# A change to a kernel

A Trainium2 kernel in raw Bass. Each change is traced through the code before it is run; then its result is given, and at the end why.

## The inputs

From the reference program:

~~~python
kernel_name = 'mk_prb_d2_jaxref_r8_a70e6d'
~~~

The reference program's inputs, by name, type and shape:

~~~text
L0_attn_x: float32 [16, 512, 128]
L0_attn_norm_w: float32 [128]
L0_attn_Wq: float32 [128, 128]
L0_attn_Wk: float32 [128, 64]
L0_attn_Wv: float32 [128, 64]
L0_attn_Wo: float32 [128, 128]
L0_attn_gate: float32 []
L0_attn_log_temperature: float32 []
L0_ffn_Wr: float32 [128, 16]
L0_ffn_br: float32 [16]
L0_ffn_W1: float32 [16, 128, 256]
L0_ffn_b1: float32 [16, 256]
L0_ffn_W2: float32 [16, 256, 128]
L0_ffn_b2: float32 [16, 128]
L1_attn_w_q: float32 [128, 128]
L1_attn_w_k: float32 [128, 32]
L1_attn_w_v: float32 [128, 32]
L1_attn_w_o: float32 [128, 128]
L1_attn_g: float32 [128]
L1_ffn_router_w: float32 [8, 128]
L1_ffn_gate_w: float32 [8, 352, 128]
L1_ffn_up_w: float32 [8, 352, 128]
L1_ffn_down_w: float32 [8, 128, 352]
~~~

## The kernel

This version passes the check below. Parts that the changes do not touch are left out, as marked.

~~~python
from contextlib import ExitStack
import numpy as np
import concourse.bass as bass
from concourse import mybir
F32 = mybir.dt.float32
BF16 = mybir.dt.bfloat16
U32 = mybir.dt.uint32
ALU = mybir.AluOpType
ACT = mybir.ActivationFunctionType
AX = mybir.AxisListType.X
P = 128
D = 128
NB, L = 16, 512
T = NB * L
NT = L // P
EPS_LN = 1e-5
H0, KV0, DH0 = 4, 2, 32
E0, F0 = 16, 256
QKV0 = D + 2 * KV0 * DH0
PRJ0 = QKV0 + E0
# ... lines 21 to 26 left out
GRP = 2 * P
REG = T + GRP
# ... lines 29 to 31 left out
    def __init__(self, eng, sem, per, passed_count=None):
        self.eng, self.sem, self.per, self.passed = eng, sem, per, passed_count
    def at(self, b):
        self.base, self.n = b * self.per, 0
    def link(self, ins):
        self.n += 1
        ins.then_inc(self.sem, 1)
        self.eng.wait_ge(self.sem, self.base + self.n)
    def link_apart(self, ins):
        self.n += 1
        ins.then_inc(self.sem, 1)
        self.eng.wait_ge(self.sem, self.base + self.n)
        passed(self.eng, self.passed)
    def end(self):
        assert self.n == self.per, (self.sem, self.n, self.per)
def passed(eng, count):
    eng.sem_inc(count, 1)
# ... lines 49 to 59 left out
    def sb(name, shape, dt=F32):
        return ctx.enter_context(nc.sbuf_tensor(name, shape, dt))
    def ps(name, shape, dt=F32):
        return ctx.enter_context(nc.psum_tensor(name, shape, dt))
    def sem(name):
        s = ctx.enter_context(nc.semaphore(name))
        taken.append(s.num)
        return s
    return sb, ps, sem
def setup(nc, k, i):
    with ExitStack() as ctx:
        sb, ps, sem = allocators(nc, ctx)
# ... lines 72 to 78 left out
        with nc.Block() as block:
            @block.sync
            def _(sp):
# ... lines 82 to 88 left out
                sp.dma_start(k.br0[:], i["br0"]).then_inc(loaded, 16)
# ... lines 90 to 109 left out
            def _(dve):
# ... lines 111 to 113 left out
                nc.vector.tensor_copy(k.w0[:, QKV0:PRJ0], w0[:, QKV0:PRJ0])
# ... lines 115 to 118 left out
                nc.vector.tensor_scalar(k.run0[:], k.iota[:, 0:E0], float(REG), None, ALU.mult)
                nc.vector.tensor_scalar(k.run1[:], k.iota[:, 0:E1], float(REG), None, ALU.mult)
                dve.wait_ge(act_made, 1)
# ... lines 122 to 127 stand in the diff
        x = sb("a_x", [P, 2, NT, D])
        xn = sb("a_xn", [P, 2, NT, D])
        xs = sb("a_xs", [P, 2, NT, D])
        stats = sb("a_stats", [P, NT, 6])
# ... lines 132 to 138 stand in the diff
        sq = sb("a_sq", [P, NT * (H0 + KV0), DH0])
        ss = sb("a_ss", [P, NT, H0 + KV0])
        ftmp = sb("a_ftmp", [P, 3, NT, H0 + KV0])
        fac = sb("a_fac", [P, NT, H0 + KV0])
        qn = sb("a_qn", [P, NT, D])
        kn = sb("a_kn", [P, NT, D])
        v = sb("a_v", [P, 2, NT, KV0 * DH0])
        qT = sb("a_qT", [P, 2, L])
        kz = sb("a_kz", [P, 2, H0, L])
        pt = sb("a_pt", [P, 2, H0, L])
# ... lines 149 to 151 left out
        lg = sb("a_lg", [P, NT, E0])
        mx8 = sb("a_mx8", [P, NT, 8])
        ix8 = sb("a_ix8", [P, NT, 8], U32)
        ixf = sb("a_ixf", [P, NT, 2])
# ... lines 156 to 158 left out
        ohp = sb("a_ohp", [P, 2, NT, E0])
        slotf = sb("a_slotf", [P, 2, NT])
        dl = sb("a_dl", [P, NT])
        el = sb("a_el", [P, NT])
        ep = sb("a_ep", [P, NT])
        meta = sb("a_meta", [P, 2, 4 * NT], U32)
        ps_t = ps("a_ps_t", [P, L])
        ps_p = ps("a_ps_p", [P, L])
        ps_s = ps("a_ps_s", [P, 2, 2, L])
# ... lines 168 to 170 left out
        x_in = [sem(f"a_x_in{p}") for p in range(2)]
        x_used, stats_ready, rstd_ready, xn_ready = sem("a_x_used"), sem("a_stats"), sem("a_rstd_r"), sem("a_xn_r")
        xT_ps, xT_sb, proj_ps, prj_sb, sq_ready = sem("a_xT_ps"), sem("a_xT_sb"), sem("a_proj"), sem("a_prj_sb"), sem("a_sq_r")
        ss_ready, fac_ready, qkv_ready = sem("a_ss_r"), sem("a_fac_r"), sem("a_qkv_r")
        qT_ps, qT_sb, kT_ps, kT_sb = sem("a_qT_ps"), sem("a_qT_sb"), sem("a_kT_ps"), sem("a_kT_sb")
        oh_ready, rank_ps, rank_used, dl_ready, el_ready, meta_ready = (
            sem("a_oh_r"), sem("a_rank"), sem("a_rank_u"), sem("a_dl_r"), sem("a_el_r"), sem("a_meta_r"))
        scattered = k.scattered0
        meta_out = [sem(f"a_meta_out{p}") for p in range(2)]
# ... lines 180 to 186 stand in the diff
                nc.vector.memset(kz[:], 0.0).then_inc(x_used, 2)
                nc.vector.memset(ss[:], 0.0)
                nc.vector.memset(mv[:], 0.0).then_inc(exp_done, 2)
                nc.vector.memset(stats[:], 0.0).then_inc(pv_tile, 2 * NT)
                nc.vector.memset(rs[:], 0.0).then_inc(wo_used, 2)
# ... lines 192 to 244 stand in the diff
                    nc.vector.tensor_tensor(qn[:].rearrange("p t (h d) -> p t h d", h=H0),
                                            prj[:, :, 0:D].rearrange("p t (h d) -> p t h d", h=H0),
                                            fac[:, :, 0:H0].unsqueeze(3).to_broadcast([P, NT, H0, DH0]), ALU.mult)
                    for r in range(H0 // KV0):
                        nc.vector.tensor_tensor(kn[:].rearrange("p t (g r d) -> p t g r d", g=KV0, d=DH0)[:, :, :, r, :],
# ... lines 250 to 547 stand in the diff
        self.scattered0, self.gathered1, self.scattered1 = ([sem(f"{n}{p}") for p in range(2)] for n in ("scat0_", "gath1_", "scat1_"))
        self.gathered2 = [sem(f"gath2_{q}") for q in range(4)]
        self.passed_dve, self.passed_pool, self.passed_sp = (sem(f"passed_{e}") for e in ("dve", "pool", "sp"))
# ... lines 551 to 553 left out
        self.ones_f = sb("ones_f", [P, DH0])
        self.zeros = sb("zeros", [P, GRP // P * D])
        self.mhalf = sb("mhalf", [P, 32])
# ... lines 557 to 564 left out
        self.br0 = sb("br0", [P, E0])
# ... lines 566 to 568 left out
def group_table(nc, k, run, n_exp, n_grp, n_slots, xs_d, meta_d, name):
    spare = n_exp * REG
    steps = T // GRP
    with ExitStack() as ctx:
        sb, ps, sem = allocators(nc, ctx)
# ... lines 574 to 580 left out
        before = sb(name + "_before", [P, n_exp])
# ... lines 582 to 588 left out
        meta = sb(name + "_meta", [P, NB, mcols], U32)
        slot = sb(name + "_slot", [P, NB, n_slots])
        first = sb(name + "_first", [P, n_exp])
        shift = sb(name + "_shift", [P, n_exp])
# ... lines 593 to 595 left out
        meta_in, meta_out, meta_new = sem(name + "_meta_in"), sem(name + "_meta_out"), sem(name + "_meta_new")
# ... lines 597 to 653 left out
def expert_ffn(nc, k, layer, xs_d, ys_d, w_d, name):
# ... lines 655 to 659 left out
    NBUF = 4
    rows = n_exp * REG
    with ExitStack() as ctx:
        sb, ps, sem = allocators(nc, ctx)
        x = sb(name + "_x", [P, NBUF, GT, D])
        w = sb(name + "_w", [P, NBUF, wcols])
        xT = sb(name + "_xT", [P, 2, GRP])
# ... lines 667 to 672 left out
        x_in = [sem(f"{name}_x_in{n}") for n in range(NBUF)]
        w_in = [sem(f"{name}_w_in{n}") for n in range(NBUF)]
        y_out = [sem(f"{name}_y_out{n}") for n in range(NBUF)]
        xT_ps, xT_sb, h_ps, g_sb, h_sb, y_ps, y_sb = (sem(f"{name}_{n}") for n in ("xT_ps", "xT_sb", "h_ps", "g_sb", "h_sb", "y_ps", "y_sb"))
        with nc.Block() as block:
            @block.sync
            def _(sp):
                def load(j, i, q):
                    row = sp.value_load(k.table[0:1, bass.ds(j, 1), 0], min_val=0, max_val=rows)
                    wrow = sp.value_load(k.table[0:1, bass.ds(j, 1), 1], min_val=0, max_val=(n_exp - 1) * P)
                    if not (isinstance(i, int) and i == 0):
                        sp.wait_ge(y_sb, j - NBUF + 1)
                    sp.dma_start(x[:, q], xs_d[bass.ds(row, GRP), :].rearrange("(t p) d -> p t d", p=P)).then_inc(x_in[q], 16)
                    sp.dma_start(w[:, q], w_d[bass.ds(wrow, P), :]).then_inc(w_in[q], 16)
                def store(j, i, q):
                    sp.wait_ge(y_sb, j + 1)
                    sp.dma_start(ys_d[bass.ds(j * GRP, GRP), :].rearrange("(t p) d -> p t d", p=P), y[:, q]).then_inc(y_out[q], 16)
# ... lines 690 to 771 left out
            def _(dve):
                def rows_of(j, i, q):
# ... lines 774 to 776 left out
                    nc.vector.tensor_copy(xT[:, q % 2, :], ps_x[q % 2][:, 0:GRP]).then_inc(xT_sb, 1)
# ... lines 778 to 786 left out
                def down(j, i, q):
# ... lines 788 to 792 left out
                    else:
                        b2 = w[:, q, wcols - D:wcols].unsqueeze(1).to_broadcast([P, GT, D])
                        dve.wait_ge(w_in[q], 16 * (i + 1))
                        nc.vector.tensor_tensor(y[:, q], src, b2, ALU.add).then_inc(y_sb, 1)
                pipeline(dve, rows_of, up, down)
TERMS = 9
SROW = TERMS * DH1
# ... lines 800 to 807 stand in the diff
        sb, ps, sem = allocators(nc, ctx)
        xb = sb("c_xb", [P, 2, NT, D])
# ... lines 810 to 814 left out
        xn = sb("c_xn", [P, 2, NT, D])
        stats = sb("c_stats", [P, NT, 6])
        mv = sb("c_mv", [P, NT, 2])
        tmp4 = sb("c_tmp4", [P, 3, NT])
        rstd = sb("c_rstd", [P, NT])
        r2 = sb("c_r2", [P, 2, NT])
        xnT = sb("c_xnT", [P, L])
        prj = sb("c_prj", [P, NT, PRJ1])
# ... lines 823 to 840 left out
        pt = sb("c_pt", [P, 2, HL, L])
# ... lines 842 to 848 left out
        ix8 = sb("c_ix8", [P, NT, 8], U32)
        ixf = sb("c_ixf", [P, NT])
# ... lines 851 to 853 left out
        ohp = sb("c_ohp", [P, NT, E1])
        slotf = sb("c_slotf", [P, NT])
# ... lines 856 to 862 left out
        gathered, scattered = k.gathered1, k.scattered1
# ... lines 864 to 866 left out
        (comb_done, stats_ready, rstd_ready, xn_ready, xr_ready, xT_ps, xT_sb, proj_ps, prj_sb, qk_ready, v_ready,
         kT_ps, kT_sb, kr_ready, km_ready, kl_ready, kb_ready, qT_ps, qT_sb, qr_ready, qm_ready, ql_ready) = sems(
            "comb", "stats_r", "rstd_r", "xn_r", "xr_r", "xT_ps", "xT_sb", "proj", "prj_sb", "qk_r", "v_r",
            "kT_ps", "kT_sb", "kr_r", "km_r", "kl_r", "kb_r", "qT_ps", "qT_sb", "qr_r", "qm_r", "ql_r")
        (mx_ps, mx_done, mt_ps, sh_ready, s_ps, exp_done, pv, ov_sb, ot_ps, ot_sb, sT_ps, sT_sb, wo_ps, wo_sb,
         sx_ready, oh_ready, rank_ps, rank_used, slot_ready, const_in) = sems(
            "mx_ps", "mx_done", "mt_ps", "sh_r", "s_ps", "exp", "pv", "ov_sb", "ot_ps", "ot_sb", "sT_ps", "sT_sb",
            "wo_ps", "wo_sb", "sx_r", "oh_r", "rank_ps", "rank_u", "slot_r", "const")
        dve_pro, dve_ln, dve_sh, dve_ot, pool_ln, made = sems("dve_pro", "dve_ln", "dve_sh", "dve_ot", "pool_ln", "made")
        with nc.Block() as block:
# ... lines 877 to 890 left out
            def _(sp):
                sp.dma_start(rf[:], rf_d.rearrange("(t p) d -> p t d", p=P)).then_inc(const_in, 16)
# ... lines 893 to 909 stand in the diff
                def load(i, o):
                    b, h, p = batch(i, o)
                    if not (isinstance(b, int) and b < 2):
                        sp.wait_ge(comb_done, b - 1)
                        passed(sp, k.passed_sp)
                    sp.dma_start(xb[:, p], base_d[bass.ds(b * L, L), :].rearrange("(t p) d -> p t d", p=P)).then_inc(base_in[p], 16)
                    sp.dma_start(mt[:, p], meta_d[bass.ds(b * P, P), :]).then_inc(meta_in[p], 16)
                def k_stack(i, o):
# ... lines 918 to 927 left out
                    for dst in (kmx, kex):
                        for a in range(3):
                            sp.dma_start(dst[3 * DH1 * a:3 * DH1 * (a + 1), p], kb[:]).then_inc(k_in[p], 16)
# ... lines 931 to 936 left out
                def shift(i, o, g):
                    b, h, p = batch(i, o)
                    sp.wait_ge(sh_ready, 4 * b + g + 1)
                    passed(sp, k.passed_sp)
                    for n in range(2):
                        sp.dma_start(qst[SROW + n:SROW + n + 1, p, HL * g:HL * (g + 1), :],
                                     shb[:, g % 2, n, :]).then_inc(sh_in[g % 2], 16)
                def store_slots(i, o):
                    b, h, p = batch(i, o)
                    sp.wait_ge(slot_ready, b + 1)
                    passed(sp, k.passed_sp)
                    sp.dma_start(meta2_d[bass.ds(b * P, P), :], sl[:, p]).then_inc(meta2_out[p], 16)
                def store_base(i, o):
                    b, h, p = batch(i, o)
                    sp.wait_ge(wo_sb, b + 1)
                    passed(sp, k.passed_sp)
# ... lines 953 to 970 stand in the diff
                load(0, 0)
                load(0, 1)
                load(0, 2)
                k_stack(0, 0)
                q_stack(0, 0)
                store_slots(0, 0)
                shift(0, 0, 0)
                bodies(sp, body)
# ... lines 979 to 983 left out
            def _(pool):
                def gather(i, o):
# ... lines 986 to 990 left out
                    for n in range(2 * NT):
                        nc.gpsimd.indirect_dma_start(
                            gy[:, p, n, :], None, ys_d,
                            bass.IndirectOffsetOnAxis(ap=mt[:, p, n:n + 1], axis=0)).then_inc(gathered[p], 16)
                def combine(ln, i, o):
# ... lines 996 to 1004 left out
                    nc.gpsimd.tensor_tensor(x1[:, p], gsum[:], xb[:, p], ALU.add).then_inc(comb_done, 1)
                def norms(ln, i, o):
# ... lines 1007 to 1114 left out
                def xT_copy(i, o):
                    b, h, p = batch(i, o)
                    act.wait_ge(xT_ps, b + 1)
                    act.wait_ge(proj_ps, 2 * b)
                    nc.scalar.activation(xnT[:], ps_j[:], ACT.Copy).then_inc(xT_sb, 1)
# ... lines 1120 to 1211 left out
                def output(i, o):
                    b, h, p = batch(i, o)
                    dve.wait_ge(wo_ps, b + 1)
                    dve.wait_ge(sx_ready, b + 1)
                    dve.wait_ge(base2_out[p], 16 * h)
                    nc.vector.tensor_tensor(bs[:, p].rearrange("p t d -> p (t d)"), ps_j[:],
                                            sx[:].rearrange("p t d -> p (t d)"), ALU.add).then_inc(wo_sb, 1)
# ... lines 1219 to 1396 left out
                def x_rows(free, i, o):
                    b, h, p = batch(i, o)
                    pe.wait_ge(*free)
                    pe.wait_ge(xn_ready, b + 1)
                    transposes(lambda t: xn[:, p, t, :], xT_ps)
                    return xT_sb, b + 1
# ... lines 1403 to 1411 left out
                def k_columns(free, i, o):
                    b, h, p = batch(i, o)
                    pe.wait_ge(*free)
                    pe.wait_ge(qk_ready, b + 1)
                    transposes(lambda t: qk[:, t, P:2 * P], kT_ps)
                    return kT_sb, b + 1
                def q_columns(free, i, o):
                    b, h, p = batch(i, o)
                    pe.wait_ge(*free)
                    pe.wait_ge(qk_ready, b + 1)
                    transposes(lambda t: qk[:, t, 0:P], qT_ps)
                    return qT_sb, b + 1
# ... lines 1424 to 1516 left out
def output_rows(nc, k, ys2_d, base2_d, meta2_d, out_d):
    NBUF = 4
    with ExitStack() as ctx:
        sb, ps, sem = allocators(nc, ctx)
# ... lines 1521 to 1530 left out
                def load(b, i, q):
                    if not isinstance(i, int):
                        sp.wait_ge(added, b - NBUF + 1)
                        passed(sp, k.passed_sp)
                    sp.dma_start(sl[:, q], meta2_d[bass.ds(b * P, P), :]).then_inc(slot_in[q], 16)
                    sp.dma_start(xb[:, q], base2_d[bass.ds(b * L, L), :].rearrange("(t p) d -> p t d", p=P)).then_inc(base_in[q], 16)
# ... lines 1537 to 1573 left out
    meta = dram("meta", [NB * P, 4 * NT], U32)
# ... lines 1575 to 1636 left out
~~~

## The check

Each version is built for the chip and then run in the instruction-level simulator with its race detector on. The run must end, and the outputs must be finite and agree with the reference within bounds. A version can fail by a data race, a semaphore race, a deadlock, NaN or inf, wrong values, a read of memory that it has not written, or a refusal by the build. The simulator fills memory that was never written with NaN and refuses most reads of bytes that still belong to an earlier tile.

## Change 1, to the kernel above

~~~diff
--- before.py
+++ after.py
@@ -122,6 +122,19 @@
                 nc.vector.tensor_scalar(k.temp[:, 2:3], k.temp[:, 1:2], -1.0, 80.0, ALU.mult, ALU.add).then_inc(dve_made, 1)
                 dve.wait_ge(dve_made, 2)
                 nc.vector.tensor_scalar(k.temp[:, 3:4], k.temp[:, 2:3], 0.0, None, ALU.min)
+def batch(i, o):
+    return 2 * i + o, i + o // 2, o % 2
+def bodies(eng, body):
+    for o in range(3):
+        body(0, o)
+    with eng.Fori(1, 6) as i:
+        body(i, 1)
+        body(i, 2)
+    for o in range(13, NB):
+        body(0, o)
+def flags(i, o):
+    static = isinstance(i, int)
+    return (not (static and o == 0), *(not (static and o >= NB - n) for n in (1, 2, 3)))
 def layer0_attention(nc, k, x_d, base_d, meta_d, xs_d):
     with ExitStack() as ctx:
         sb, ps, sem = allocators(nc, ctx)
@@ -132,7 +145,7 @@
         mv = sb("a_mv", [P, NT, 2])
         tmp4 = sb("a_tmp4", [P, 3, NT])
         rstd = sb("a_rstd", [P, NT])
-        r2 = sb("a_r2", [P, NT])
+        r2 = sb("a_r2", [P, 2, NT])
         r2sq = sb("a_r2sq", [P, NT])
         xnT = sb("a_xnT", [P, L])
         prj = sb("a_prj", [P, NT, PRJ0])
@@ -180,7 +193,7 @@
         s_ps, exp_done, masked, pv_tile = sem("a_s_ps"), sem("a_exp"), sem("a_masked"), sem("a_pvt")
         norm_done, wo_ps, wo_used = sem("a_norm"), sem("a_wo_ps"), sem("a_wo_used")
         base_out = [sem(f"a_base_out{p}") for p in range(2)]
-        dve_pro, dve_main, pool_pro, act_seed = sem("a_dve_pro"), sem("a_dve_main"), sem("a_pool_pro"), sem("a_seed")
+        dve_ln, dve_qkv, dve_main, pool_ln, pool_fac = (sem(f"a_{n}") for n in ("dve_ln", "dve_qkv", "dve_main", "pool_ln", "pool_fac"))
         with nc.Block() as block:
             @block.vector
             def _(dve):
@@ -192,53 +205,75 @@
         with nc.Block() as block:
             @block.sync
             def _(sp):
-                def load(b, i, p):
+                def load(i, o):
+                    b, h, p = batch(i, o)
                     sp.wait_ge(x_used, b + 1)
                     passed(sp, k.passed_sp)
                     sp.dma_start(x[:, p], x_d[bass.ds(b * L, L), :].rearrange("(t p) d -> p t d", p=P)).then_inc(x_in[p], 16)
-                def store(b, i, p):
+                def store_meta(i, o):
+                    b, h, p = batch(i, o)
                     sp.wait_ge(meta_ready, b + 1)
                     passed(sp, k.passed_sp)
                     sp.dma_start(meta_d[bass.ds(b * P, P), :], meta[:, p]).then_inc(meta_out[p], 16)
+                def store_base(i, o):
+                    b, h, p = batch(i, o)
                     sp.wait_ge(wo_used, b + 3)
                     passed(sp, k.passed_sp)
                     sp.dma_start(base_d[bass.ds(b * L, L), :].rearrange("(t p) d -> p t d", p=P), bs[:, p]).then_inc(base_out[p], 16)
-                load(0, 0, 0)
-                load(1, 0, 1)
-                with sp.Fori(0, NB // 2 - 1) as i:
-                    for p in range(2):
-                        load(2 * i + p + 2, i + 1, p)
-                        store(2 * i + p, i, p)
-                for p in range(2):
-                    store(NB - 2 + p, NB // 2 - 1, p)
+                def body(i, o):
+                    prev, nxt, nxt2, nxt3 = flags(i, o)
+                    if prev:
+                        store_base(i, o - 1)
+                    if nxt3:
+                        load(i, o + 3)
+                    if nxt:
+                        store_meta(i, o + 1)
+                for o in range(3):
+                    load(0, o)
+                store_meta(0, 0)
+                bodies(sp, body)
+                store_base(0, NB - 1)
                 for p in range(2):
                     sp.wait_ge(meta_out[p], 16 * (NB // 2))
                     sp.wait_ge(base_out[p], 16 * (NB // 2))
             @block.vector
             def _(dve):
-                pro = Chain(dve, dve_pro, PRO_DVE_A, k.passed_dve)
-                main = Chain(dve, dve_main, 1, k.passed_dve)
-                def prologue(b, i, p):
-                    pro.at(b)
-                    dve.wait_ge(x_in[p], 16 * (i + 1))
+                ln = Chain(dve, dve_ln, 1, k.passed_dve)
+                heads = Chain(dve, dve_qkv, PRO_DVE_A, k.passed_dve)
+                main = Chain(dve, dve_main, 1)
+                def statistics(i, o):
+                    b, h, p = batch(i, o)
+                    ln.at(b)
+                    dve.wait_ge(x_in[p], 16 * (h + 1))
                     dve.wait_ge(rstd_ready, b)
                     for t in range(NT):
                         last = nc.vector.bn_stats(stats[:, t, :], x[:, p, t, :])
-                    pro.link_apart(last)
+                    ln.link_apart(last)
                     for t in range(NT):
                         last = nc.vector.bn_aggr(mv[:, t, :], stats[:, t, :])
                     last.then_inc(stats_ready, 1)
+                    ln.end()
+                def normal_rows(i, o):
+                    b, h, p = batch(i, o)
                     dve.wait_ge(rstd_ready, b + 1)
-                    dve.wait_ge(scattered[p], 16 * 2 * NT * i)
+                    dve.wait_ge(scattered[p], 16 * 2 * NT * h)
                     for t in range(NT):
                         last = nc.vector.tensor_scalar(xn[:, p, t, :], x[:, p, t, :], mv[:, t, 0:1], rstd[:, t:t + 1],
                                                        ALU.subtract, ALU.mult)
                     last.then_inc(xn_ready, 1)
+                def keep_sum(i, o):
+                    b, h, p = batch(i, o)
                     dve.wait_ge(xn_ready, b + 1)
                     dve.wait_ge(wo_used, b + 1)
                     nc.vector.scalar_tensor_tensor(xs[:, p], xn[:, p], 2.0, x[:, p], ALU.mult, ALU.add).then_inc(x_used, 1)
+                def square_sums(i, o):
+                    b, h, p = batch(i, o)
                     dve.wait_ge(sq_ready, b + 1)
+                    dve.wait_ge(fac_ready, b)
                     nc.vector.tensor_reduce(ss[:].rearrange("p t h -> p (t h)"), sq[:], AX, ALU.add).then_inc(ss_ready, 1)
+                def heads_rows(i, o):
+                    b, h, p = batch(i, o)
+                    heads.at(b)
                     dve.wait_ge(fac_ready, b + 1)
                     dve.wait_ge(kT_ps, b)
                     dve.wait_ge(pv_tile, NT * (b + 1))
@@ -250,298 +285,362 @@
                                                 prj[:, :, D:D + KV0 * DH0].rearrange("p t (h d) -> p t h d", h=KV0),
                                                 fac[:, :, H0:H0 + KV0].unsqueeze(3).to_broadcast([P, NT, KV0, DH0]), ALU.mult)
                     nc.vector.tensor_tensor(v[:, p], prj[:, :, D + KV0 * DH0:QKV0],
-                                            r2[:].unsqueeze(2).to_broadcast([P, NT, KV0 * DH0]), ALU.mult).then_inc(qkv_ready, 1)
-                    pro.link_apart(nc.vector.tensor_tensor(lg[:], prj[:, :, QKV0:PRJ0],
-                                                     k.br0[:].unsqueeze(1).to_broadcast([P, NT, E0]), ALU.add))
+                                            r2[:, p].unsqueeze(2).to_broadcast([P, NT, KV0 * DH0]), ALU.mult).then_inc(qkv_ready, 1)
+                def choose(i, o):
+                    b, h, p = batch(i, o)
+                    heads.link_apart(nc.vector.tensor_tensor(lg[:], prj[:, :, QKV0:PRJ0],
+                                                             k.br0[:].unsqueeze(1).to_broadcast([P, NT, E0]), ALU.add))
                     for t in range(NT):
                         last = nc.vector.max(mx8[:, t, :], lg[:, t, :])
-                    pro.link_apart(last)
+                    heads.link_apart(last)
                     for t in range(NT):
                         last = nc.vector.max_index(ix8[:, t, :], mx8[:, t, :], lg[:, t, :])
                     dve.wait_ge(el_ready, b)
                     nc.vector.tensor_tensor(dl[:], mx8[:, :, 1], mx8[:, :, 0], ALU.subtract).then_inc(dl_ready, 1)
                     dve.wait_ge(dl_ready, b + 1)
-                    pro.link(nc.vector.tensor_copy(ixf[:], ix8[:, :, 0:2]))
+                    heads.link(nc.vector.tensor_copy(ixf[:], ix8[:, :, 0:2]))
                     for c in range(2):
                         last = nc.vector.tensor_tensor(oh[:, c], k.iota[:, 0:E0].unsqueeze(1).to_broadcast([P, NT, E0]),
                                                        ixf[:, :, c].unsqueeze(2).to_broadcast([P, NT, E0]), ALU.is_equal)
-                    pro.link(last)
+                    heads.link(last)
                     nc.vector.tensor_tensor(ohb[:], oh[:, 0], oh[:, 1], ALU.add).then_inc(oh_ready, 1)
+                def kz_rows(i, o):
+                    b, h, p = batch(i, o)
+                    dve.wait_ge(kT_ps, b + 1)
+                    for head in range(H0):
+                        r = slice(head * DH0, (head + 1) * DH0)
+                        last = nc.vector.tensor_copy(kz[r, p, head, :], ps_t[r, :])
+                    last.then_inc(kT_sb, 1)
+                def slots(i, o):
+                    b, h, p = batch(i, o)
                     dve.wait_ge(rank_ps, b + 1)
                     for t in range(NT):
                         nc.vector.tensor_tensor(pos[:, t], ps_p[:, RT + t * E0:RT + (t + 1) * E0], k.run0[:], ALU.add)
                         last = nc.vector.tensor_tensor(k.run0[:], ps_p[:, RT + (NT + t) * E0:RT + (NT + t + 1) * E0],
                                                        k.run0[:], ALU.add)
                         if t < NT - 1:
-                            pro.link(last)
+                            heads.link(last)
                     last.then_inc(rank_used, 1)
                     dve.wait_ge(rank_used, b + 1)
                     for c in range(2):
                         last = nc.vector.tensor_tensor(ohp[:, c], oh[:, c], pos[:], ALU.mult)
-                    pro.link(last)
-                    pro.link(nc.vector.tensor_reduce(slotf[:].rearrange("p c t -> p (c t)"),
-                                                     ohp[:].rearrange("p c t e -> p (c t) e"), AX, ALU.add))
+                    heads.link(last)
+                    heads.link(nc.vector.tensor_reduce(slotf[:].rearrange("p c t -> p (c t)"),
+                                                       ohp[:].rearrange("p c t e -> p (c t) e"), AX, ALU.add))
                     dve.wait_ge(el_ready, b + 1)
-                    dve.wait_ge(meta_out[p], 16 * i)
-                    pro.link(nc.vector.tensor_scalar(ep[:], el[:], 1.0, None, ALU.add))
+                    dve.wait_ge(meta_out[p], 16 * h)
+                    dve.wait_ge(scattered[p], 16 * 2 * NT * h)
+                    heads.link(nc.vector.tensor_scalar(ep[:], el[:], 1.0, None, ALU.add))
                     wts = meta[:, p].bitcast(F32)
-                    pro.link(nc.vector.reciprocal(wts[:, 2 * NT:3 * NT], ep[:]))
+                    heads.link(nc.vector.reciprocal(wts[:, 2 * NT:3 * NT], ep[:]))
                     nc.vector.tensor_tensor(wts[:, 3 * NT:4 * NT], el[:], wts[:, 2 * NT:3 * NT], ALU.mult)
                     nc.vector.tensor_copy(meta[:, p, 0:2 * NT], slotf[:].rearrange("p c t -> p (c t)")).then_inc(meta_ready, 1)
-                    dve.wait_ge(kT_ps, b + 1)
-                    for h in range(H0):
-                        r = slice(h * DH0, (h + 1) * DH0)
-                        last = nc.vector.tensor_copy(kz[r, p, h, :], ps_t[r, :])
-                    last.then_inc(kT_sb, 1)
-                    pro.end()
-                def finish(b, i, p):
+                    heads.end()
+                def normalise(i, o):
+                    b, h, p = batch(i, o)
                     main.at(b)
                     dve.wait_ge(pv_tile, NT * (b + 3))
                     main.link(nc.vector.reciprocal(rs[:], ps_d[:]))
                     dve.wait_ge(wo_ps, b)
                     nc.vector.tensor_tensor(attnT[:], ps_v[:], rs[:], ALU.mult).then_inc(norm_done, 1)
+                    main.end()
+                def add_output(i, o):
+                    b, h, p = batch(i, o)
                     dve.wait_ge(wo_ps, b + 1)
-                    dve.wait_ge(base_out[p], 16 * i)
+                    dve.wait_ge(base_out[p], 16 * h)
                     nc.vector.scalar_tensor_tensor(bs[:, p].rearrange("p t d -> p (t d)"), ps_t[:], k.gate[:, 0:1],
                                                    xs[:, p].rearrange("p t d -> p (t d)"), ALU.mult, ALU.add).then_inc(wo_used, 1)
-                    main.end()
-                prologue(0, 0, 0)
-                with dve.Fori(0, NB // 2 - 1) as i:
-                    prologue(2 * i + 1, i, 1)
-                    finish(2 * i, i, 0)
-                    prologue(2 * i + 2, i + 1, 0)
-                    finish(2 * i + 1, i, 1)
-                prologue(NB - 1, NB // 2 - 1, 1)
-                finish(NB - 2, NB // 2 - 1, 0)
-                finish(NB - 1, NB // 2 - 1, 1)
+                def body(i, o):
+                    prev, nxt, nxt2, nxt3 = flags(i, o)
+                    if prev:
+                        normalise(i, o - 1)
+                    if nxt2:
+                        statistics(i, o + 2)
+                    if prev:
+                        add_output(i, o - 1)
+                    if nxt:
+                        heads_rows(i, o + 1)
+                        choose(i, o + 1)
+                        kz_rows(i, o + 1)
+                        keep_sum(i, o + 1)
+                    if nxt2:
+                        normal_rows(i, o + 2)
+                    if nxt:
+                        slots(i, o + 1)
+                    if nxt2:
+                        square_sums(i, o + 2)
+                statistics(0, 0)
+                normal_rows(0, 0)
+                square_sums(0, 0)
+                heads_rows(0, 0)
+                choose(0, 0)
+                kz_rows(0, 0)
+                keep_sum(0, 0)
+                statistics(0, 1)
+                normal_rows(0, 1)
+                slots(0, 0)
+                square_sums(0, 1)
+                bodies(dve, body)
+                normalise(0, NB - 1)
+                add_output(0, NB - 1)
             @block.gpsimd
             def _(pool):
-                pro = Chain(pool, pool_pro, PRO_POOL_A, k.passed_pool)
-                def norms(b, i, p):
-                    pro.at(b)
+                ln = Chain(pool, pool_ln, 6, k.passed_pool)
+                fc = Chain(pool, pool_fac, 3, k.passed_pool)
+                def norms(i, o):
+                    b, h, p = batch(i, o)
+                    ln.at(b)
                     pool.wait_ge(stats_ready, b + 1)
                     pool.wait_ge(xn_ready, b)
-                    pool.wait_ge(qkv_ready, b)
+                    pool.wait_ge(fac_ready, b)
+                    if not (isinstance(b, int) and b < 2):
+                        pool.wait_ge(qkv_ready, b - 1)
                     passed(pool, k.passed_pool)
-                    pro.link(nc.gpsimd.tensor_scalar(tmp4[:, 0], mv[:, :, 1], EPS_LN, None, ALU.add))
-                    pro.link(nc.gpsimd.tensor_tensor(rstd[:], tmp4[:, 0], k.mhalf[:, 0:NT], ALU.pow))
-                    pro.link(nc.gpsimd.tensor_tensor(tmp4[:, 1], rstd[:], rstd[:], ALU.mult))
-                    pro.link_apart(nc.gpsimd.tensor_tensor(tmp4[:, 2], tmp4[:, 1], mv[:, :, 1], ALU.mult))
-                    pro.link(nc.gpsimd.tensor_scalar(tmp4[:, 0], tmp4[:, 2], 1e-6, None, ALU.add))
-                    pro.link(nc.gpsimd.tensor_tensor(r2[:], tmp4[:, 0], k.mhalf[:, 0:NT], ALU.pow))
-                    nc.gpsimd.tensor_tensor(r2sq[:], r2[:], r2[:], ALU.mult).then_inc(rstd_ready, 1)
-                def factors(b, i, p):
+                    ln.link(nc.gpsimd.tensor_scalar(tmp4[:, 0], mv[:, :, 1], EPS_LN, None, ALU.add))
+                    ln.link(nc.gpsimd.tensor_tensor(rstd[:], tmp4[:, 0], k.mhalf[:, 0:NT], ALU.pow))
+                    ln.link(nc.gpsimd.tensor_tensor(tmp4[:, 1], rstd[:], rstd[:], ALU.mult))
+                    ln.link_apart(nc.gpsimd.tensor_tensor(tmp4[:, 2], tmp4[:, 1], mv[:, :, 1], ALU.mult))
+                    ln.link(nc.gpsimd.tensor_scalar(tmp4[:, 0], tmp4[:, 2], 1e-6, None, ALU.add))
+                    ln.link(nc.gpsimd.tensor_tensor(r2[:, p], tmp4[:, 0], k.mhalf[:, 0:NT], ALU.pow))
+                    nc.gpsimd.tensor_tensor(r2sq[:], r2[:, p], r2[:, p], ALU.mult).then_inc(rstd_ready, 1)
+                    ln.end()
+                def factors(i, o):
+                    b, h, p = batch(i, o)
+                    fc.at(b)
                     pool.wait_ge(ss_ready, b + 1)
                     pool.wait_ge(rstd_ready, b + 1)
+                    pool.wait_ge(qkv_ready, b)
                     bc = r2sq[:].unsqueeze(2).to_broadcast([P, NT, H0 + KV0])
-                    pro.link_apart(nc.gpsimd.tensor_tensor(ftmp[:, 0], ss[:], bc, ALU.mult))
-                    pro.link(nc.gpsimd.tensor_scalar(ftmp[:, 1], ftmp[:, 0], 1e-24, None, ALU.max))
-                    pro.link(nc.gpsimd.tensor_tensor(ftmp[:, 2].rearrange("p t h -> p (t h)"),
-                                                     ftmp[:, 1].rearrange("p t h -> p (t h)"),
-                                                     k.mhalf[:, 0:NT * (H0 + KV0)], ALU.pow))
-                    nc.gpsimd.tensor_tensor(fac[:], ftmp[:, 2], r2[:].unsqueeze(2).to_broadcast([P, NT, H0 + KV0]),
+                    fc.link_apart(nc.gpsimd.tensor_tensor(ftmp[:, 0], ss[:], bc, ALU.mult))
+                    fc.link(nc.gpsimd.tensor_scalar(ftmp[:, 1], ftmp[:, 0], 1e-24, None, ALU.max))
+                    fc.link(nc.gpsimd.tensor_tensor(ftmp[:, 2].rearrange("p t h -> p (t h)"),
+                                                    ftmp[:, 1].rearrange("p t h -> p (t h)"),
+                                                    k.mhalf[:, 0:NT * (H0 + KV0)], ALU.pow))
+                    nc.gpsimd.tensor_tensor(fac[:], ftmp[:, 2], r2[:, p].unsqueeze(2).to_broadcast([P, NT, H0 + KV0]),
                                             ALU.mult).then_inc(fac_ready, 1)
-                    pro.end()
-                def scatter(b, i, p):
-                    pool.wait_ge(meta_ready, b + 1)
-                    passed(pool, k.passed_pool)
-                    for c in range(2):
-                        for t in range(NT):
-                            nc.gpsimd.indirect_dma_start(
-                                xs_d, bass.IndirectOffsetOnAxis(ap=meta[:, p, c * NT + t:c * NT + t + 1], axis=0),
-                                xn[:, p, t, :], None).then_inc(scattered[p], 16)
-                def mask(b, u):
+                    fc.end()
+                def scatter(i, o, c):
+                    b, h, p = batch(i, o)
+                    if c == 0:
+                        pool.wait_ge(meta_ready, b + 1)
+                        passed(pool, k.passed_pool)
+                    for t in range(NT):
+                        nc.gpsimd.indirect_dma_start(
+                            xs_d, bass.IndirectOffsetOnAxis(ap=meta[:, p, c * NT + t:c * NT + t + 1], axis=0),
+                            xn[:, p, t, :], None).then_inc(scattered[p], 16)
+                def mask(i, o, u):
+                    b, h, p = batch(i, o)
                     kt, pr = u // 2, u % 2
                     pool.wait_ge(exp_done, 8 * b + u + 3)
                     passed(pool, k.passed_pool)
                     blk = pt[:, kt % 2, 2 * pr:2 * pr + 2, 0:P]
                     nc.gpsimd.affine_select(out=blk, in_=blk, compare_op=ALU.is_ge, fill=0.0, base=0,
                                             pattern=[[0, 2], [1, P]], channel_multiplier=-1).then_inc(masked, 1)
-                def body(b, bn, i_n, p_n):
-                    norms(bn, i_n, p_n)
-                    for u in range(6):
-                        mask(b, u)
-                    factors(bn, i_n, p_n)
-                    mask(b, 6)
-                    mask(b, 7)
-                    scatter(bn, i_n, p_n)
-                norms(0, 0, 0)
-                factors(0, 0, 0)
+                def body(i, o):
+                    prev, nxt, nxt2, nxt3 = flags(i, o)
+                    if nxt:
+                        factors(i, o + 1)
+                    for u in range(3):
+                        mask(i, o, u)
+                    if nxt2:
+                        norms(i, o + 2)
+                    for u in range(3, 6):
+                        mask(i, o, u)
+                    if nxt:
+                        scatter(i, o + 1, 0)
+                    mask(i, o, 6)
+                    mask(i, o, 7)
+                    if nxt:
+                        scatter(i, o + 1, 1)
+                norms(0, 0)
+                factors(0, 0)
+                norms(0, 1)
                 scatter(0, 0, 0)
-                with pool.Fori(0, NB // 2 - 1) as i:
-                    body(2 * i, 2 * i + 1, i, 1)
-                    body(2 * i + 1, 2 * i + 2, i + 1, 0)
-                body(NB - 2, NB - 1, NB // 2 - 1, 1)
-                for u in range(8):
-                    mask(NB - 1, u)
+                scatter(0, 0, 1)
+                bodies(pool, body)
                 for p in range(2):
                     pool.wait_ge(scattered[p], 16 * 2 * NT * (NB // 2))
             @block.scalar
             def _(act):
-                def xT_copy(b):
+                def xT_copy(i, o):
+                    b, h, p = batch(i, o)
                     act.wait_ge(xT_ps, b + 1)
                     act.wait_ge(proj_ps, NT * b)
                     nc.scalar.activation(xnT[:], ps_t[:], ACT.Copy).then_inc(xT_sb, 1)
-                def prj_copy(b, t):
+                def prj_copy(i, o, t):
+                    b, h, p = batch(i, o)
                     act.wait_ge(proj_ps, NT * b + t + 1)
                     if t == 0:
                         act.wait_ge(qkv_ready, b)
                         act.wait_ge(oh_ready, b)
                     nc.scalar.activation(prj[:, t, :], ps_p[:, 0:PRJ0], ACT.Copy).then_inc(prj_sb, 1)
-                def squares(b):
+                def squares(i, o):
+                    b, h, p = batch(i, o)
                     act.wait_ge(prj_sb, NT * (b + 1))
                     act.wait_ge(ss_ready, b)
                     nc.scalar.activation(sq[:].rearrange("p (t h) d -> p t (h d)", t=NT), prj[:, :, 0:D + KV0 * DH0],
                                          ACT.Square).then_inc(sq_ready, 1)
-                def qT_copy(b, p):
+                def qT_copy(i, o):
+                    b, h, p = batch(i, o)
                     act.wait_ge(qT_ps, b + 1)
                     act.wait_ge(pv_tile, NT * (b + 1))
                     nc.scalar.activation(qT[:, p, :], ps_t[:], ACT.Copy).then_inc(qT_sb, 1)
-                def odds(b):
+                def odds(i, o):
+                    b, h, p = batch(i, o)
                     act.wait_ge(dl_ready, b + 1)
                     act.wait_ge(meta_ready, b)
                     nc.scalar.activation(el[:], dl[:], ACT.Exp).then_inc(el_ready, 1)
-                def exps(b, u):
+                def exps(i, o, u):
+                    b, h, p = batch(i, o)
                     kt, pr = u // 2, u % 2
                     n = L - kt * P
                     act.wait_ge(s_ps, 8 * b + u + 1)
                     act.wait_ge(pv_tile, NT * (b + 1) + kt + 3)
                     nc.scalar.activation(pt[:, kt % 2, 2 * pr:2 * pr + 2, 0:n], ps_s[:, u % 2, :, 0:n], ACT.Exp,
                                          bias=k.temp[:, 3:4], scale=k.temp[:, 1:2]).then_inc(exp_done, 1)
-                def body(b, bn, pn):
-                    exps(b, 0)
-                    exps(b, 1)
-                    xT_copy(bn)
-                    exps(b, 2)
-                    prj_copy(bn, 0)
-                    exps(b, 3)
-                    prj_copy(bn, 1)
-                    exps(b, 4)
-                    prj_copy(bn, 2)
-                    exps(b, 5)
-                    prj_copy(bn, 3)
-                    squares(bn)
-                    exps(b, 6)
-                    exps(b, 7)
-                    qT_copy(bn, pn)
-                    odds(bn)
-                xT_copy(0)
-                for t in range(NT):
-                    prj_copy(0, t)
-                squares(0)
+                def body(i, o):
+                    prev, nxt, nxt2, nxt3 = flags(i, o)
+                    for u in range(4):
+                        exps(i, o, u)
+                    if nxt:
+                        qT_copy(i, o + 1)
+                    exps(i, o, 4)
+                    if nxt:
+                        odds(i, o + 1)
+                    exps(i, o, 5)
+                    if nxt2:
+                        xT_copy(i, o + 2)
+                    exps(i, o, 6)
+                    if nxt2:
+                        prj_copy(i, o + 2, 0)
+                    exps(i, o, 7)
+                    if nxt2:
+                        for t in range(1, NT):
+                            prj_copy(i, o + 2, t)
+                        squares(i, o + 2)
+                def rows(o):
+                    xT_copy(0, o)
+                    for t in range(NT):
+                        prj_copy(0, o, t)
+                    squares(0, o)
+                rows(0)
+                odds(0, 0)
                 qT_copy(0, 0)
-                odds(0)
-                with act.Fori(0, NB // 2 - 1) as i:
-                    body(2 * i, 2 * i + 1, 1)
-                    body(2 * i + 1, 2 * i + 2, 0)
-                body(NB - 2, NB - 1, 1)
-                for u in range(8):
-                    exps(NB - 1, u)
+                rows(1)
+                bodies(act, body)
             @block.tensor
             def _(pe):
                 def transposes(src, done):
                     for t in range(NT):
                         last = nc.tensor.transpose(ps_t[:, t * P:(t + 1) * P], src[:, t, :], k.ident[:])
                     last.then_inc(done, 1)
-                def xT(b, p):
+                def x_rows(i, o):
+                    b, h, p = batch(i, o)
                     pe.wait_ge(xn_ready, b + 1)
-                    pe.wait_ge(wo_used, b + 1)
+                    pe.wait_ge(kT_sb, b)
                     transposes(xn[:, p], xT_ps)
-                def project(b, t):
+                def project(i, o, t):
+                    b, h, p = batch(i, o)
                     pe.wait_ge(xT_sb, b + 1)
                     pe.wait_ge(prj_sb, NT * b + t)
+                    if t == 0:
+                        pe.wait_ge(rank_used, b)
                     nc.tensor.matmul(ps_p[:, 0:PRJ0], xnT[:, t * P:(t + 1) * P], k.w0[:], start=True, stop=True).then_inc(proj_ps, 1)
-                def ranks(b):
+                def ranks(i, o):
+                    b, h, p = batch(i, o)
                     pe.wait_ge(oh_ready, b + 1)
                     pe.wait_ge(rank_used, b)
                     pe.wait_ge(prj_sb, NT * (b + 1))
                     flat = ohb[:].rearrange("p t e -> p (t e)")
                     nc.tensor.matmul(ps_p[:, RT:RT + NT * E0], k.tri[:], flat, start=True, stop=True)
                     nc.tensor.matmul(ps_p[:, RT + NT * E0:RT + 2 * NT * E0], k.ones_b[:], flat, start=True, stop=True).then_inc(rank_ps, 1)
-                def qT_(b):
+                def q_columns(i, o):
+                    b, h, p = batch(i, o)
                     pe.wait_ge(qkv_ready, b + 1)
                     pe.wait_ge(xT_sb, b + 1)
+                    pe.wait_ge(wo_used, b + 1)
                     transposes(qn, qT_ps)
-                def kT_(b):
+                def k_columns(i, o):
+                    b, h, p = batch(i, o)
                     pe.wait_ge(qT_sb, b + 1)
                     transposes(kn, kT_ps)
-                def scores(b, p, u):
+                def scores(i, o, u):
+                    b, h, p = batch(i, o)
                     kt, pr = u // 2, u % 2
                     if u == 0:
                         pe.wait_ge(qT_sb, b + 1)
                         pe.wait_ge(kT_sb, b + 1)
                     pe.wait_ge(exp_done, 8 * b + u + 1)
                     for j in range(2):
-                        h = 2 * pr + j
-                        last = nc.tensor.matmul(ps_s[:, u % 2, j, 0:L - kt * P], kz[:, p, h, kt * P:(kt + 1) * P],
+                        head = 2 * pr + j
+                        last = nc.tensor.matmul(ps_s[:, u % 2, j, 0:L - kt * P], kz[:, p, head, kt * P:(kt + 1) * P],
                                                 qT[:, p, kt * P:L], start=True, stop=True)
                     last.then_inc(s_ps, 1)
-                def values(b, p, kt):
+                def values(i, o, kt):
+                    b, h, p = batch(i, o)
                     pe.wait_ge(masked, 8 * b + 2 * kt + 2)
                     if kt == 0:
                         pe.wait_ge(norm_done, b)
                     n = L - kt * P
                     for dst, ones in ((ps_v, False), (ps_d, True)):
-                        for h in range(H0):
-                            g = h // (H0 // KV0)
+                        for head in range(H0):
+                            g = head // (H0 // KV0)
                             w = k.ones_f[:, 0:DH0] if ones else v[:, p, kt, g * DH0:(g + 1) * DH0]
-                            last = nc.tensor.matmul(dst[h * DH0:(h + 1) * DH0, kt * P:L], w, pt[:, kt % 2, h, 0:n],
+                            last = nc.tensor.matmul(dst[head * DH0:(head + 1) * DH0, kt * P:L], w, pt[:, kt % 2, head, 0:n],
                                                     start=kt == 0, stop=kt == NT - 1)
                     last.then_inc(pv_tile, 1)
-                def output(b, kT_batches):
+                def output(i, o):
+                    b, h, p = batch(i, o)
                     pe.wait_ge(norm_done, b + 1)
-                    pe.wait_ge(kT_sb, kT_batches)
+                    if isinstance(b, int) and b >= NB - 2:
+                        pe.wait_ge(kT_sb, NB)
+                    else:
+                        pe.wait_ge(xT_sb, b + 3)
                     for t in range(NT):
                         last = nc.tensor.matmul(ps_t[:, t * P:(t + 1) * P], attnT[:, t * P:(t + 1) * P], k.wo0[:], start=True, stop=True)
                     last.then_inc(wo_ps, 1)
-                def body(b, p, bn, pn):
-                    scores(b, p, 0)
-                    scores(b, p, 1)
-                    xT(bn, pn)
-                    scores(b, p, 2)
-                    project(bn, 0)
-                    values(b, p, 0)
-                    scores(b, p, 3)
-                    project(bn, 1)
-                    scores(b, p, 4)
-                    project(bn, 2)
-                    values(b, p, 1)
-                    scores(b, p, 5)
-                    project(bn, 3)
-                    scores(b, p, 6)
-                    values(b, p, 2)
-                    scores(b, p, 7)
-                    ranks(bn)
-                    qT_(bn)
-                    values(b, p, 3)
-                    kT_(bn)
-                    output(b, b + 2)
-                xT(0, 0)
-                for t in range(NT):
-                    project(0, t)
-                ranks(0)
-                qT_(0)
-                kT_(0)
-                with pe.Fori(0, NB // 2 - 1) as i:
-                    body(2 * i, 0, 2 * i + 1, 1)
-                    body(2 * i + 1, 1, 2 * i + 2, 0)
-                body(NB - 2, 0, NB - 1, 1)
-                b = NB - 1
-                scores(b, 1, 0)
-                scores(b, 1, 1)
-                scores(b, 1, 2)
-                values(b, 1, 0)
-                scores(b, 1, 3)
-                scores(b, 1, 4)
-                values(b, 1, 1)
-                scores(b, 1, 5)
-                scores(b, 1, 6)
-                values(b, 1, 2)
-                scores(b, 1, 7)
-                values(b, 1, 3)
-                output(b, NB)
-PRO_DVE_A = 12
-PRO_POOL_A = 9
+                def body(i, o):
+                    prev, nxt, nxt2, nxt3 = flags(i, o)
+                    for u in range(3):
+                        scores(i, o, u)
+                    if prev:
+                        output(i, o - 1)
+                    values(i, o, 0)
+                    scores(i, o, 3)
+                    if nxt:
+                        q_columns(i, o + 1)
+                    scores(i, o, 4)
+                    if nxt:
+                        k_columns(i, o + 1)
+                    values(i, o, 1)
+                    if nxt:
+                        ranks(i, o + 1)
+                    scores(i, o, 5)
+                    if nxt2:
+                        x_rows(i, o + 2)
+                    scores(i, o, 6)
+                    if nxt2:
+                        project(i, o + 2, 0)
+                    values(i, o, 2)
+                    scores(i, o, 7)
+                    if nxt2:
+                        project(i, o + 2, 1)
+                        project(i, o + 2, 2)
+                    values(i, o, 3)
+                    if nxt2:
+                        project(i, o + 2, 3)
+                def rows(o):
+                    x_rows(0, o)
+                    for t in range(NT):
+                        project(0, o, t)
+                rows(0)
+                ranks(0, 0)
+                q_columns(0, 0)
+                k_columns(0, 0)
+                rows(1)
+                bodies(pe, body)
+                output(0, NB - 1)
+PRO_DVE_A = 11
 class Kept:
     def __init__(self, nc, ctx):
         sb, _, sem = allocators(nc, ctx)
@@ -800,8 +899,6 @@
 KROWS = 96
 QSCALE = float(D) ** -0.5
 PRO_DVE_C, LN_DVE_C, LN_POOL_C = 9, 1, 8
-def batch(i, o):
-    return 2 * i + o, i + o // 2, o % 2
 def layer1_attention(nc, k, ys_d, base_d, meta_d, rf_d, base2_d, meta2_d, xs2_d):
     HL = KV1
     with ExitStack() as ctx:
@@ -893,17 +990,6 @@
                 sp.wait_ge(made, 4)
                 sp.dma_start(kex[SROW:SROW + 2], ones2[:]).then_inc(const_in, 16)
                 sp.wait_ge(const_in, 32)
-        def bodies(eng, body):
-            for o in range(3):
-                body(0, o)
-            with eng.Fori(1, 6) as i:
-                body(i, 1)
-                body(i, 2)
-            for o in range(13, NB):
-                body(0, o)
-        def flags(i, o):
-            static = isinstance(i, int)
-            return (not (static and o == 0), *(not (static and o >= NB - n) for n in (1, 2, 3)))
         with nc.Block() as block:
             @block.sync
             def _(sp):
@@ -953,18 +1039,17 @@
                     sp.dma_start(base2_d[bass.ds(b * L, L), :].rearrange("(t p) d -> p t d", p=P), bs[:, p]).then_inc(base2_out[p], 16)
                 def body(i, o):
                     prev, nxt, nxt2, nxt3 = flags(i, o)
+                    shift(i, o, 1)
                     if nxt:
                         k_stack(i, o + 1)
-                    shift(i, o, 1)
-                    if nxt:
                         q_stack(i, o + 1)
                     if nxt3:
                         load(i, o + 3)
-                    if nxt:
-                        store_slots(i, o + 1)
                     if prev:
                         store_base(i, o - 1)
                     shift(i, o, 2)
+                    if nxt:
+                        store_slots(i, o + 1)
                     shift(i, o, 3)
                     if nxt:
                         shift(i, o + 1, 0)
~~~

### Trace

1. The diff, hunk by hunk.
 - Hunk 1 and the two later removals put `batch`, `bodies` and `flags` at module level above `layer0_attention`; `bodies` and `flags` were inside layer 1, and `batch` just before it.
 - `r2` becomes `[P, 2, NT]`, which is 16 more bytes per partition.
 - Five chain semaphores replace four (`dve_pro`, `dve_main`, `pool_pro`, `act_seed`).
 - Layer 0 SP: three loads up front, separate `store_meta` and `store_base`.
 - Layer 0 DVE: prologue and finish are split into eleven functions. `slots` gains a `scattered` wait, `square_sums` gains a `fac_ready` wait.
 - Layer 0 Pool: `norms` runs two batches ahead, `factors` one; `scatter` is split by `c`.
 - Layer 0 ACT and PE: the row work runs two batches ahead, q/k one ahead, `output` one behind. Banks `ps_t`, `ps_p`, `ps_v` and `ps_d` are shared in a new order.
 - `PRO_DVE_A` goes from 12 to 11; `PRO_POOL_A` is removed.
 - Layer 1 SP: `shift(1)` now precedes `k_stack`, and `store_slots` follows `shift(2)`.

2. Names and indices. `batch` gives b = 2i+o, h = i+o//2, p = o%2, so h = b//2 for static and loop calls. `bodies` covers 0..2, then i = 1..5 with o = 1,2 (b = 3..12), then 13..15. `load(i, o+3)` reaches 15 at b = 12, and `flags` stops it at 13. The printed layer 0 lines outside the hunks use none of `act_seed`, `dve_pro` or `pool_pro`. Closed.

3. Do the chain counts match the asserts?
 - `ln` on DVE: one link, per 1.
 - `heads`: lg, mx8, ixf, oh (4), three in the rank loop (7), ohp, slotf, ep, reciprocal: 11, as `PRO_DVE_A = 11`.
 - Pool: `ln` has 6, `fc` has 3. `main` has 1, and never calls `link_apart`, so its missing count is unused.
 - No second `heads.at` falls between `heads_rows(b)` and `slots(b)`. Closed.

4. `ps_t` has four writers. In body o PE issues output(o-1), q(o+1), k(o+1), x_rows(o+2).
 - `output` waits `xT_sb` ≥ b+3 = o+2: xT_copy(o+1) has read the bank.
 - q waits `wo_used` ≥ o+2: seed 2 plus o additions, so add_output(o-1) is done.
 - k waits `qT_sb` ≥ o+2. x_rows(o+2) waits `kT_sb` ≥ o+2, so kz_rows(o+1) is done.
 - Tail: output(14) takes `kT_sb` ≥ 16, the last k copy. output(15) waits `norm_done` 16, from normalise(15), issued after add_output(14). The Trainium skill calls VectorE a strict FIFO; a linked reciprocal also lies between them.
 - Prologue: q(0) waits `xT_sb` 1, and x_rows(1) waits `kT_sb` 1. Closed.

5. `ps_p` holds project columns 0..271 and the ranks; RT's value is left out. Could project(o+2, 0) write while slots(o+1) reads the bank? The new `pe.wait_ge(rank_used, b)` at t = 0 demands o+2, meaning slots(o+1) has finished its PSUM reads. ranks(o+1) waits `prj_sb` ≥ 4(o+2), so ACT has read the whole of project(o+1). Neither group accumulates. Closed.

6. `ps_v`, `ps_d` and `attnT`. values(o, 0) waits `norm_done` ≥ o, so normalise(o-1) has read both. normalise(o-1) waits `pv_tile` ≥ 4(o+2) = 8 + 4o, exactly values up to o-1. `attnT` waits `wo_ps` ≥ o-1, output(o-2). Closed.

7. Buffers that now live longer.
 - `x[p]`: load(b) waits `x_used` ≥ b+1 = seed 2 plus keep_sum through b-2.
 - `xs[p]`: keep_sum(o+1) waits `wo_used` ≥ o+2, so add_output(o-1) has read it.
 - `xn[p]`: normal_rows(o+2) waits `scattered[p]` ≥ 128·h, all scatters of batch o. Those follow `meta_ready`, hence ranks(o), hence x_rows(o).
 - `r2[p]`: norms(b) waits `qkv_ready` ≥ b-1, so heads_rows(b-2) is done; b < 2 needs none.
 - `r2sq`: norms(b) waits `fac_ready` ≥ b. `rstd`: it waits `xn_ready` ≥ b.
 - `mv`: statistics(b) waits `rstd_ready` ≥ b, and slots(b-2) with its links lies between normal_rows(b-1) and it in the steady body.
 - `ss`: the new `fac_ready` ≥ b wait. `fac`: factors waits `qkv_ready` ≥ b.
 - `prj`: prj_copy(b, 0) waits `qkv_ready` and `oh_ready` ≥ b; the lg read precedes the latter through links.
 - `meta[p]`: slots waits both `meta_out` and `scattered`. `v`, `qT` and `kz` rest on `pv_tile` ≥ 4(b+1), values(b-2). Closed.

8. Same-engine reads after writes, since the Trainium skill warns that DRAIN alone does not make them safe. xn to keep_sum: `xn_ready` wait. ix8 to ixf: `dl_ready` wait on a later DVE instruction. pos: `rank_used`. run0: the three links in the rank loop, then `rank_used`. r2sq to factors: `rstd_ready`, which also covers Pool's cross-core case. xs to add_output: many linked instructions later. Closed.

9. Does the prologue deadlock? DVE statistics(0), normal_rows(0); ACT and PE rows(0); square_sums(0); Pool factors(0); heads_rows(0), choose(0). PE ranks(0) takes `oh_ready` 1, then q(0); ACT runs odds(0), qT_copy(0); k(0), kz_rows(0), keep_sum(0) gives `x_used` 3, which frees load(2). statistics(1), norms(1), normal_rows(1), slots(0) raises `rank_used` 1, which project(1, 0) needs. rows(1) then feeds square_sums(1). SP's store_meta(0) follows load(2). It ends.

10. Does a middle body, say o = 6, deadlock?
 - Pool factors(7) needs square_sums(7), the last DVE work of body 5; its squares(7) ends ACT body 5.
 - DVE normalise(5) needs values(5); statistics(8) needs load(8), which follows keep_sum(6) of body 5. add_output(5) needs output(5), after scores 0..2 on PE.
 - heads_rows(7) releases q(7), which sits after scores 3. ACT exps(0..3) come first, then qT_copy(7), so k(7) follows. Mask 3 needs only exps 3; norms(8) ahead of it needs statistics(8), issued before add_output.
 - normal_rows(8) needs norms(8) and scatter(6), from Pool body 5. x_rows(8) follows scores 5; xT_copy(8) follows exps 5, and scores 5 needs exps 3.
 - project(8, 0) needs slots(7)'s ranks, issued before scores 5. scatter(7, 0) needs odds(7), after exps 4. Masks 6 and 7 come behind it, and values 3 behind them. No step looks back on itself.

11. Last bodies: b = 14 has `nxt` only, b = 15 only `prev`. SP then stores 15 after `wo_used` ≥ 18 = 2 + 16. Final waits are 16·8 for meta and base and 128·8 for scatters, all matching.

12. Semaphore counts. `scattered[p]` ≥ 128·h is met only when all earlier scatters of that parity are complete, since scatter(b) waits `meta_ready` raised after it. `x_in[p]` ≥ 16(h+1) likewise: load(b+2) needs keep_sum(b), after that wait. The seeds 2, 2, 2 and 8 match the offsets used.

13. Layer 1 SP order. shift(o, 1) needs `sh_ready` ≥ 4b+2, made for batch o. Could its producer sit behind work that needs k_stack(o+1)? Those DVE and PE orders are left out. By name k_stack(o+1) fills the other slot p for the next batch, and shift(o+1, 0) still comes after both stacks. store_slots after shift(2) delays only a store. The rows written stay disjoint; no fault shows, but a hidden order keeps some doubt.

14. Weighing. The riskiest new access is project(o+2, 0) into `ps_p` beside the rank reads, closed by `pe.wait_ge(rank_used, b)`; next is the reuse of `r2[:, p]`, closed by `qkv_ready` ≥ b-1. No printed line leaves a race or a cycle. The remaining doubt is a deadlock from the layer 1 reordering. The forecast is a pass.

Verdict before the run: it passes the check (chance of passing: 83 in 100).

### Result

The version passed the check.

## Why change 1 passed

A near version failed with a data race:

~~~text
PsumBankConflict: PSUM bank conflict (core 0): PE WRITE(a_ps_p) and the earlier DVE READ(a_ps_p) both use PSUM bank 1, partitions 0-31, and nothing orders them: the earlier instruction is DVE instruction #70 and engine PE is only synchronized with DVE instructions through #62.
Prior Instruction I-371 : DVE TensorTensor out=[dt.float32@run0_set:[[16, 128], [1, 16]]] in=[dt.float32@a_ps_p_set+400:[[512, 128], [1, 16]], dt.float32@run0_set:[[16, 128], [1, 16]]] op=AluOpType.add  update:S[a_rank_u]++1
[cut]
~~~

From that version to this one:

~~~diff
--- before.py
+++ after.py
@@ -544,4 +544,6 @@
                     pe.wait_ge(xT_sb, b + 1)
                     pe.wait_ge(prj_sb, NT * b + t)
+                    if t == 0:
+                        pe.wait_ge(rank_used, b)
                     nc.tensor.matmul(ps_p[:, 0:PRJ0], xnT[:, t * P:(t + 1) * P], k.w0[:], start=True, stop=True).then_inc(proj_ps, 1)
                 def ranks(i, o):
~~~

The tightest place is bank `a_ps_p`. Each batch's projection writes columns 0 to 271, while DVE's `slots` reads rank columns higher in the same bank.

Before the change, `kT_sb` was raised after the rank reads. The wait `pe.wait_ge(kT_sb, b + 1)` in `scores` therefore also covered them. Change 1 puts `kz_rows` ahead of `slots`, so that cover is gone, and `x_rows` is held only by `xn_ready` and `kT_sb`. The new `pe.wait_ge(rank_used, b)` at `t == 0` restores the order.

The near version lacks exactly those two lines. Its message names DVE #70, the `run0` add that raises `a_rank_u`, with PE synchronized only through #62. The eight adds of one `slots` call directly follow `normal_rows`, whose last instruction raises `xn_ready`. So #62 is likely the end of `normal_rows(0, 1)` and the writer likely `project(0, 1, 0)`; the part of the message shown, which is cut, does not name the PE instruction.

The deciding rule is in the message and in the Trainium skill's PSUM page: two engines on one bank and quadrant collide even at disjoint columns.

On a chip. No chip run of this version is shown, and a pass in the simulator leaves that open.

The trace in hindsight. The forecast was right. Step 5 decided it: `rank_used` ≥ o+2 before project(o+2, 0) means the reads of slots(o+1) are done. The near version's message confirms that risk.

Two steps contain a false statement. Step 1 says the DVE work is "split into eleven functions"; there are ten, from `statistics` to `add_output`, besides `body`. Step 11 says "b = 14 has `nxt` only"; `flags` gives both `prev` and `nxt` true there, and only `prev` at 15. Neither changes the outcome.

Step 5 left RT's value unprinted, and step 13 rested on left-out layer 1 orders. The pass settles step 13's deadlock doubt in the simulator only.

To carry over. When a software pipeline is reordered so that a semaphore is raised earlier than before, check which PSUM reads its waits used to cover, and look for a direct wait on the last reader before the bank's next matmul, even at disjoint columns.
